# A change to a kernel

A Trainium2 kernel in raw Bass. Each change is traced through the code before it is run; then its result is given, and at the end why.

## The inputs

From the reference program:

~~~python
kernel_name = 'mk_gnn_preln_d1_gnn_r64_586c95'
~~~

The reference program's inputs, by name, type and shape:

~~~text
x: float32 [100000, 160]
src: int32 [25000]
dst: int32 [25000]
edge_attr_3: float32 [25000, 3]
edge_attr_64: float32 [25000, 64]
L0_gnn_W_skip0: float32 [64, 96]
L0_gnn_W_skip1: float32 [32, 32]
L0_gnn_W_nl0: float32 [64, 64]
L0_gnn_W_nl1: float32 [32, 32]
L0_gnn_W_fc1: float32 [64, 64]
L0_gnn_W_fc2: float32 [64, 224]
L0_gnn_W_out_s: float32 [96, 96]
L0_gnn_W_out_v: float32 [128, 32]
~~~

## The kernel

This version passes the check below. Parts that the changes do not touch are left out, as marked.

~~~python
from contextlib import ExitStack
import concourse.bass as bass
from concourse import mybir
ALU = mybir.AluOpType
ACT = mybir.ActivationFunctionType
F32 = mybir.dt.float32
F16 = mybir.dt.float16
BF16 = mybir.dt.bfloat16
I32 = mybir.dt.int32
AX_X = mybir.AxisListType.X
P = 128
EPS = 1e-5
def gnn_layer(nc, x, src, dst, edge_vec, edge_feat_t, w_skip0, w_skip1, w_nl0, w_nl1,
# ... lines 14 to 21 left out
    ET, NT = src.shape
    GE = 4
    NG = NT // GE
    EF = w_fc1.shape[0]
    assert NT % GE == 0 and NG % 2 == 0
# ... lines 27 to 32 left out
    NB = NM * BPM
    CAP = P // 2
    BR, BLOCK, BATCH = 20, 10, 5
    W_EVEN, W_ODD, SHARE, ROUND = 2.0 ** 4, 2.0 ** -12, 2.0 ** 16, 1.5 * 2.0 ** 23
    assert NT % BR == 0 and BR == 2 * BLOCK and BLOCK * ET < 2048 and ET * NT < 2 ** 15
# ... lines 38 to 41 left out
    messages = nc.dram_tensor("messages", (1 + ET * NT, MW), F32).ap()
    with ExitStack() as ctx:
        def sb(name, shape, dt=F32):
            return ctx.enter_context(nc.sbuf_tensor(name, shape, dt))
        def sem(name):
            return ctx.enter_context(nc.semaphore(name))
        ident = sb("ident", [P, P])
        tri_before = sb("tri_before", [ET, ET], F16)
        tri_rest = sb("tri_rest", [ET, ET], F16)
# ... lines 51 to 53 left out
        iota_slot = sb("iota_slot", [P, P], F16)
# ... lines 55 to 58 left out
        src_i = sb("src_i", [ET, NT], I32)
        dst_i = sb("dst_i", [P, NT], I32)
        row_i = sb("row_i", [ET, BLOCK], I32)
        tmp_a = sb("tmp_a", [ET, NT], I32)
        tmp_b = sb("tmp_b", [ET, NT], I32)
        tmp_c = sb("tmp_c", [ET, NT], I32)
        bin_of = sb("bin_of", [ET, NT])
        place_of = sb("place_of", [ET, NT, 2])
        odd = sb("odd", [ET, NT])
        weight = sb("weight", [ET, NT])
        first_slot = sb("first_slot", [ET, NT])
        rounder = sb("rounder", [ET, BATCH])
        unit = sb("unit", [ET, NT])
        unit_odd = sb("unit_odd", [ET, NT])
        sign = sb("sign", [ET, NT])
        row_no = sb("row_no", [ET, BLOCK])
        neg_row = sb("neg_row", [ET, BLOCK])
        part_i = sb("part_i", [P, 1], I32)
        unit_of_slot = sb("unit_of_slot", [P, 1])
        vec = sb("vec", [ET, NT, 3])
        vec_sq = sb("vec_sq", [ET, NT, 3])
        vec_d2 = sb("vec_d2", [ET, NT])
        vec_r = sb("vec_r", [ET, NT])
        vec_n = sb("vec_n", [ET, 2, NT])
        hat = sb("hat", [ET, NT, 4])
        slots_i = sb("slots_i", [P, NB], I32)
        tab_row = sb("tab_row", [P, 2, NB])
        empty = sb("empty", [P, 2, NB])
        whole = sb("whole", [ET, NB])
# ... lines 88 to 99 left out
        bin_hot = sb("bin_hot", [ET, BR, NB], F16)
        rank_junk = sb("rank_junk", [ET, 2, NB], BF16)
        rank = sb("rank", [ET, BR])
        both = sb("both", [ET, 2, BATCH])
        share = sb("share", [ET, 2, BATCH])
        evens = sb("evens", [ET, 2, BATCH])
        slot = sb("slot", [ET, BR])
        off_slot = sb("off_slot", [ET, 2, P])
        slot_v = sb("slot_v", [ET, BLOCK, P], F16)
# ... lines 109 to 113 left out
        U, XU = 4, 8
        LV = 16
        SEED = 1597463007.0
        xb = sb("xb", [P, XU, G, F])
# ... lines 118 to 147 left out
        NC = NT // RC
# ... lines 149 to 167 left out
        s_tab = sem("s_tab")
        s_sqrt = sem("s_sqrt")
        s_wready = sem("s_wready")
        s_row0 = sem("s_row0")
        s_held = sem("s_held")
        s_warm = sem("s_warm")
        b_hot = sem("b_hot")
        b_pre = sem("b_pre")
        b_rank = sem("b_rank")
        b_off = sem("b_off")
        b_slot = sem("b_slot")
        b_split = sem("b_split")
        b_share = sem("b_share")
        b_dec = sem("b_dec")
        b_empty = sem("b_empty")
        b_const = sem("b_const")
        b_tab = sem("b_tab")
        b_rows_sb = sem("b_rows_sb")
        b_most = sem("b_most")
# ... lines 187 to 192 stand in the diff
        e_f = [sem("e_f0"), sem("e_f1")]
        e_dot = sem("e_dot")
        e_cross = sem("e_cross")
        e_hu = sem("e_hu")
        e_fix = sem("e_fix")
        e_sums = sem("e_sums")
        e_var = sem("e_var")
        e_pw = sem("e_pw")
        e_ln = sem("e_ln")
        e_norm = sem("e_norm")
        e_t = sem("e_t")
        e_ht = sem("e_ht")
        e_h1 = sem("e_h1")
        e_hid = sem("e_hid")
        e_w = sem("e_w")
        e_wsb = sem("e_wsb")
        e_xs = sem("e_xs")
        e_px = sem("e_px")
        e_w4xv = sem("e_w4xv")
# ... lines 212 to 218 left out
        class Nodes:
            def __init__(self, name):
                self.x = [sem(f"{name}_x{u}") for u in range(XU)]
# ... lines 222 to 225 left out
                self.norm = sem(f"{name}_norm")
# ... lines 227 to 260 left out
        def wait(eng, s, value):
            if not (isinstance(value, int) and value <= 0):
                eng.wait_ge(s, value)
        def earlier(q, b, depth, per):
            return q // depth * per if isinstance(q, int) else (q - b) * (per // depth)
        def edge_tiles(eng, body):
            def round_b(q):
                for k in range(BR):
                    body(q * BR + k, k, q)
            round_b(0)
            with eng.Fori(1, NT // BR - 1) as q:
                round_b(q)
            round_b(NT // BR - 1)
        def tile_exists(t):
            return not isinstance(t, int) or 0 <= t < NT
        def groups(eng, body):
            loops = (NG - 3 - D) // D
# ... lines 278 to 282 left out
            for q in range(D * (loops + 1), NG + 3):
                body(q, q % D)
        def within(q):
            return not isinstance(q, int) or 0 <= q < NG
# ... lines 287 to 290 left out
        def macros(eng, body):
            full = (NM - 4 - XU) // XU
            for i in range(XU):
                body(i, i % XU)
            with eng.Fori(0, full) as r:
                for u in range(XU):
                    body(XU * r + (XU + u), u)
            for i in range(XU + XU * full, NM):
                body(i, i % XU)
        def macro_exists(i):
            return not isinstance(i, int) or 0 <= i < NM
        with ExitStack() as psum_ctx:
# ... lines 303 to 305 left out
            p_cnt = [bank[0][0:ET, 512 * j:512 * j + NB] for j in range(2)]
            p_tab = [bank[1][:, 0:NB], bank[2][:, 0:NB]]
# ... lines 308 to 316 left out
            def turned(p, t):
                return p_tt_odd if isinstance(p, int) and p == NG - 1 and t % 2 == 1 else p_tt
            def copies(p, t):
                return GE * p + t - 1 if isinstance(p, int) and p == NG - 1 and t > 0 else GE * p + t
# ... lines 321 to 324 left out
            def _(sp):
# ... lines 326 to 342 left out
                def load_f(q, c):
                    wait(sp, e_h1, q - 1)
                    sp.dma_start(ef[:, c, :], edge_feat_t[bass.ds(q * (2 * EF), 2 * EF), :]).then_inc(e_f[c], 16)
                load_f(0, 0)
                def round_e(q, b):
                    if within(q + 1):
                        load_f(q + 1, 1 - b % 2)
                    if isinstance(q, int) and q - 3 == NG - 1:
                        store_half(q - 3, 1 - b % 2, 0)
                        store_half(q - 3, 1 - b % 2, 1)
                    elif within(q - 3):
                        store_msgs(q - 3, 1 - b % 2)
                def nodes(n, every, parts=(*ROWS, ROOT, INDEX, OPEN, ROUNDS)):
# ... lines 356 to 361 left out
                    def store_o(i, u):
                        sp.wait_ge(n.res, i + 1)
                        if isinstance(i, int) and i == NM - 1:
# ... lines 365 to 369 left out
                    if OPEN in parts:
                        for i in range(XU):
# ... lines 372 to 374 left out
                    def round_n(i, u):
                        if macro_exists(i - 1):
                            store_o(i - 1, (u + 7) % XU)
                        if isinstance(i, int) and i + 7 == NM - 1:
                            load_last((u + 7) % XU)
                        elif macro_exists(i + 7) and macro_exists(i - 1):
                            load_x(i + 7, (u + 7) % XU)
# ... lines 382 to 389 left out
                    store_o(NM - 1, (NM - 1) % XU)
# ... lines 391 to 393 left out
                groups(sp, round_e)
                nodes(main, False, (ROUNDS,))
                sp.wait_ge(b_fin, 1)
                with sp.If(sp.value_load(most_i[0:1, 0:1]) > CAP):
                    nodes(redo, True)
            @block.gpsimd
            def _(pool):
                pool.memset(dst_i[:], 0).then_inc(s_pad, 1)
                pool.memset(neg_half[:], -0.5).then_inc(s_const, 1)
                pool.memset(ident[:], 0.0).then_inc(s_gp_steps, 1)
                pool.memset(tri_before[:], 0.0).then_inc(s_gp_steps, 1)
                pool.memset(tri_rest[:], 0.0).then_inc(s_gp_steps, 1)
                pool.iota(iota_i[:], pattern=[[1, 512]], base=0, channel_multiplier=0).then_inc(s_const, 1)
                pool.iota(row_i[:], pattern=[[ET, BLOCK]], base=1, channel_multiplier=1).then_inc(s_const, 1)
                pool.iota(part_i[:], pattern=[[0, 1]], base=0, channel_multiplier=1).then_inc(s_const, 1)
                pool.wait_ge(s_gp_steps, 3)
                pool.affine_select(out=ident[:], in_=ident[:], compare_op=ALU.not_equal, fill=1.0, base=0,
                                   pattern=[[-1, P]], channel_multiplier=1).then_inc(s_const, 1)
                pool.affine_select(out=tri_before[:], in_=tri_before[:], compare_op=ALU.is_ge, fill=1.0, base=0,
# ... lines 413 to 423 stand in the diff
                def scales(q, b):
                    pool.wait_ge(e_var, q + 1)
                    pool.tensor_tensor(e_rstd[:, b, :], e_sum[:, b, 4, :], neg_half[0:ET, 0:GE], ALU.pow).then_inc(e_pw, 1)
                gathers(0, 0)
                gathers(1, 1)
                def tile_b(t, k, q):
                    if k % BATCH == BATCH - 1:
                        n, b, first = BR // BATCH * q + k // BATCH, k // BATCH % 2, k - BATCH + 1
                        tiles = bass.ds(t - BATCH + 1, BATCH)
                        ranks = rank[:, first:k + 1]
                        pool.wait_ge(b_rank, t + 1)
                        wait(pool, b_slot, (BR - BR // BATCH) * (q - 1) + k - k // BATCH)
                        pool.tensor_tensor(both[:, b, :], ranks, unit[:, tiles], ALU.mult).then_inc(b_split, 1)
                        pool.tensor_tensor(share[:, b, :], ranks, unit_odd[:, tiles], ALU.mult).then_inc(b_share, 1)
                        pool.wait_ge(b_split, 4 * n + 1)
                        pool.tensor_tensor(evens[:, b, :], both[:, b, :], rounder[:], ALU.add).then_inc(b_split, 1)
                        pool.wait_ge(b_share, 2 * n + 1)
                        pool.tensor_tensor(share[:, b, :], share[:, b, :], first_slot[:, tiles], ALU.add).then_inc(b_share, 1)
                        pool.wait_ge(b_split, 4 * n + 2)
                        pool.tensor_tensor(evens[:, b, :], evens[:, b, :], rounder[:], ALU.subtract).then_inc(b_split, 1)
                        pool.wait_ge(b_split, 4 * n + 3)
                        pool.tensor_tensor(evens[:, b, :], evens[:, b, :], sign[:, tiles], ALU.mult).then_inc(b_split, 1)
                        pool.wait_ge(b_split, 4 * n + 4)
                        pool.wait_ge(b_share, 2 * n + 2)
                        pool.tensor_tensor(slot[:, first:k + 1], evens[:, b, :], share[:, b, :], ALU.add).then_inc(b_dec, 1)
                        r = k % BLOCK
                        wait(pool, b_tab, t - BLOCK + 1)
                        pool.wait_ge(b_dec, n + 1)
# ... lines 452 to 464 stand in the diff
                    if within(q + 2):
                        scales(q + 2, (b + 2) % D)
                    if within(q - 1):
                        p = q - 1
                        h = hat[:, bass.ds(p * GE, GE), :]
                        pool.wait_ge(e_w4xv, p + 1)
                        wait(pool, e_tp, p)
                        pool.tensor_tensor(cr_a[:, :, 0:2, :], w4xv[:, :, 1:3, :],
                                           h[:, :, 2:4].unsqueeze(3).to_broadcast((ET, GE, 2, V)), ALU.mult)
                        pool.tensor_tensor(cr_a[:, :, 2, :], w4xv[:, :, 0, :],
                                           h[:, :, 1:2].to_broadcast((ET, GE, V)), ALU.mult).then_inc(e_gp, 1)
                def nodes(n, every):
                    def fetch(i, u):
                        m = u % U
                        wait(pool, n.z, 2 * (i - U) + 2)
                        pool.wait_ge(n.idx, i + 1)
                        pool.sem_inc(s_held, 1)
                        for k in range(BPM):
                            pool.indirect_dma_start(mg[:, m, k, :], None, messages[:, :],
# ... lines 484 to 488 left out
                    def round_n(i, u):
                        if macro_exists(i + 2) and not every:
                            fetch(i + 2, (u + 2) % XU)
                    macros(pool, round_n)
                groups(pool, round_e)
                pool.wait_ge(b_fin, 1)
                pool.wait_ge(s_row0, 16)
                pool.wait_ge(e_st[0], 16 * (NG // 2))
                pool.wait_ge(e_st[1], 16 * (NG // 2 + 1))
                nodes(main, False)
                pool.wait_ge(b_fin, 1)
# ... lines 500 to 503 left out
            def _(dve):
# ... lines 505 to 517 left out
                def rows_of(q, b):
                    wait(dve, e_x[b], earlier(q, b, D, 64))
# ... lines 520 to 524 left out
                dve.tensor_copy(iota_slot[:], iota_i[:, 0:P])
# ... lines 526 to 533 left out
                link(dve.tensor_scalar(weight[:], odd[:], W_ODD - W_EVEN, W_EVEN, ALU.mult, ALU.add))
# ... lines 535 to 554 left out
                def stats_e(q, b):
                    dve.wait_ge(e_x[b], earlier(q, b, D, 64) + 64)
                    wait(dve, e_norm, q - D + 1)
                    layer_norm(xg[0:ET, b, :, :], e_stat[:, b, :, :], e_sum[:, b, :, :], e_sums, 3 * q, e_var)
                dve.memset(empty[:, 0, :], 0.0)
                link(dve.memset(empty[:, 1, :], 0.5))
                def bins_of(t, k):
                    wait(dve, b_tab, t - BR + 1)
                    dve.tensor_scalar(bin_hot[:, k, :], iota_bin[0:ET, :], bin_of[:, bass.ds(t, 1)],
                                      weight[:, bass.ds(t, 1)], ALU.is_equal, ALU.mult).then_inc(b_hot, 1)
                for t in range(4):
                    bins_of(t, t)
                dve.tensor_scalar(first_slot[:], odd[:], float(CAP), None, ALU.mult)
                dve.memset(rounder[:], ROUND)
                dve.tensor_scalar(unit[:], odd[:], 1.0 / W_ODD / W_EVEN - W_EVEN ** -2, W_EVEN ** -2, ALU.mult, ALU.add)
                dve.tensor_scalar(unit_odd[:], odd[:], SHARE / W_ODD / W_EVEN, None, ALU.mult)
                dve.tensor_scalar(sign[:], odd[:], -SHARE - 1.0, 1.0, ALU.mult, ALU.add)
                dve.tensor_copy(row_no[:], row_i[:])
                link(dve.tensor_copy(unit_of_slot[:], part_i[:]))
                dve.tensor_scalar(neg_row[:], row_no[:], -1.0, None, ALU.mult).then_inc(b_const, 1)
                link(dve.tensor_scalar(unit_of_slot[:], unit_of_slot[:], float(CAP), None, ALU.is_ge))
                link(dve.tensor_scalar(unit_of_slot[:], unit_of_slot[:], 1.0 / W_ODD - 1.0 / W_EVEN, 1.0 / W_EVEN,
# ... lines 577 to 582 left out
                dve.tensor_copy(place_of[:, :, 1], src_i[:])
                def tile_b(t, k, q):
                    if k % BLOCK == 3 and not (isinstance(t, int) and t < BR):
                        m = 2 * q + k // BLOCK - 2
                        r = k // BLOCK % 2
                        dve.wait_ge(b_tab, t - 13)
                        dve.scalar_tensor_tensor(out=empty[:, r, :], in0=p_tab[r], scalar=0.0, in1=empty[:, r, :],
                                                 op0=ALU.is_equal, op1=ALU.add).then_inc(b_empty, 1)
                    wait(dve, b_rank, t - 1)
                    wait(dve, b_dec, BR // BATCH * q + k // BATCH + 1 - BR // BATCH)
                    dve.wait_ge(b_pre, t + 1)
                    dve.tensor_tensor_reduce(out=rank_junk[:, k % 2, :], in0=bin_hot[:, k, :], in1=p_cnt[k % 2], scale=1.0,
                                             scalar=0.0, op0=ALU.mult, op1=ALU.add,
                                             accum_out=rank[:, k:k + 1]).then_inc(b_rank, 1)
                    if tile_exists(t + 4):
                        bins_of(t + 4, (k + 4) % BR)
                    if isinstance(t, int) and t == BATCH:
                        stats_e(0, 0)
                    if isinstance(t, int) and t == BLOCK + BATCH:
                        stats_e(1, 1)
# ... lines 603 to 616 stand in the diff
                dve.tensor_scalar(wo_u[S:2 * S, :], wo_u[S:2 * S, :], 3.0 ** 0.5 / 64.0, None, ALU.mult)
                dve.tensor_scalar(wo_u[0:V, :], wo_u[0:V, :], 1.0 / 64.0, None, ALU.mult)
                dve.tensor_scalar(wo_u[V:2 * V, :], wo_u[V:2 * V, :], 1.5 ** 0.5 / 64.0, None, ALU.mult)
                for j in range(2):
                    same, cross = slice(2 * V * j, 2 * V * j + V), slice(2 * V * j + V, 2 * V * j + 2 * V)
                    dve.tensor_scalar(wo_v[same, :], wo_v[same, :], 1.0 / 64.0, None, ALU.mult)
                    last = dve.tensor_scalar(wo_v[cross, :], wo_v[cross, :], 1.5 ** 0.5 / 64.0, None, ALU.mult)
# ... lines 624 to 635 stand in the diff
                        last = dve.scalar_tensor_tensor(out=tab_row[:, r, :], in0=empty[:, r, :], scalar=2.0 * BLOCK * ET,
                                                        in1=tab_row[:, r, :], op0=ALU.mult, op1=ALU.add)
# ... lines 638 to 646 stand in the diff
                    dve.reduce_max(most[:, 0:1], rest[:], AX_X)
                    dve.tensor_tensor(whole[:], whole[:], rest[:], ALU.subtract).then_inc(b_most, 1)
                    dve.wait_ge(b_most, 3)
                    dve.reduce_max(most[:, 1:2], whole[:], AX_X).then_inc(b_most, 1)
                    dve.wait_ge(b_most, 4)
                    dve.tensor_scalar(most[:, 2:3], most[:, 1:2], SHARE, None, ALU.mult).then_inc(b_most, 1)
                    dve.wait_ge(b_most, 5)
                    dve.tensor_tensor(most[:, 3:4], most[:, 0:1], most[:, 2:3], ALU.max).then_inc(b_most, 1)
                    dve.wait_ge(b_most, 6)
                    dve.tensor_copy(most_i[:], most[:, 3:4]).then_inc(b_fin, 1)
                def products(p, c):
                    w = w_sb[:, c, :, :]
                    h3 = hat[:, bass.ds(p * GE, GE), 0:3].unsqueeze(3)
                    h = hat[:, bass.ds(p * GE, GE), :]
                    dve.wait_ge(e_wsb, p + 1)
                    dve.wait_ge(e_xs, p + 1)
                    wait(dve, e_gp, p)
                    wait(dve, e_tp, p)
                    wait(dve, e_tt, GE * (p - 1))
# ... lines 666 to 690 left out
                def complete(p, c):
# ... lines 692 to 694 left out
                    wait(dve, e_fix, p)
# ... lines 696 to 707 left out
                                      h3, ALU.mult).then_inc(e_hu, 1)
                    dve.wait_ge(e_hu, p + 1 + j)
                    dve.tensor_tensor(v, v, hu[:, two, :, :], ALU.add)
                    dve.tensor_copy(msg[:, c, two, LOCAL:NODE + 1], place_of[:, bass.ds(p * GE + 2 * j, 2), :]
                                    ).then_inc(e_fix, 1)
                def round_e(q, b):
                    if within(q + 1):
                        shift_e(q + 1, (b + 1) % D)
                    if within(q + 2):
                        stats_e(q + 2, (b + 2) % D)
                    if within(q + 4):
                        rows_of(q + 4, b)
                    if isinstance(q, int) and q - 3 == NG - 1:
                        complete_half(q - 3, (b + 1) % 2, 0)
                        complete_half(q - 3, (b + 1) % 2, 1)
                        nodes(main, False, (ROOT,))
                    elif within(q - 3):
                        complete(q - 3, (b + 1) % 2)
                    if within(q - 1):
# ... lines 727 to 732 stand in the diff
                        nodes(main, False, (OPEN,))
                def nodes(n, every, parts=(*ROWS, ROOT, INDEX, OPEN, ROUNDS)):
                    def stats_n(i, u, first=0, last=G):
                        if first == 0:
                            dve.wait_ge(n.x[u], earlier(i, u, XU, 16) + 16)
                        for g in range(first, last):
                            done = dve.bn_stats(n_stat[:, u // U, u % U * G + g, :], xb[:, u, g, :])
                        if last == G and (u % U == U - 1 or isinstance(i, int) and i == NM - 1):
                            done.then_inc(n.root, 1)
                    def level(i, u):
                        return (i - u) * (LV // U) + u // U * LV
                    def spread(i, u):
                        b, base = u // U, level(i, u)
                        stat, sums = n_stat[:, b, :, :], n_sum[:, b, :, :]
                        dve.wait_ge(n.root, base + 1)
                        dve.tensor_tensor(sums[:, 0, :], stat[:, :, 1], stat[:, :, 4], ALU.subtract)
                        dve.tensor_tensor(sums[:, 1, :], stat[:, :, 2], stat[:, :, 5], ALU.add)
                        dve.tensor_tensor(sums[:, 2, :], stat[:, :, 1], stat[:, :, 4], ALU.add).then_inc(n.root, 1)
                    def squares(i, u):
# ... lines 752 to 767 left out
                    def seed(i, u):
                        b, base = u // U, level(i, u)
                        wait(dve, n.norm, 2 * (i - U))
# ... lines 771 to 793 left out
                    def hot_n(i, u, half):
                        m = u % U
                        if half == 0:
                            dve.wait_ge(n.g[m], earlier(i, m, U, 64) + 64)
                            wait(dve, n.z, 2 * (i - 2) + 2)
                        bins = slice(2 * half, 2 * half + 2)
                        made = dve.tensor_tensor(hot[:, u % 2, bins, :], iota_local[:].unsqueeze(1).to_broadcast((P, 2, P)),
                                                 mg[:, m, bins, LOCAL:LOCAL + 1].to_broadcast((P, 2, P)), ALU.is_equal)
                        if half == 1:
                            made.then_inc(n.hot, 1)
                    def gate(i, u, h):
                        if h == 0:
                            wait(dve, n.st[u % U], earlier(i, u % U, U, 16))
# ... lines 807 to 819 left out
                    def places(i):
                        def chunk(k, b):
                            c = i * NC + k
                            dve.wait_ge(r_m[b], (c + (2 if b == 0 else 1)) // 2 * 16 if isinstance(c, int)
# ... lines 824 to 827 left out
                            for t in range(RC):
                                m = c * RC + t
                                dve.wait_ge(r_used, m - 1 + CREDIT)
                                dve.tensor_scalar(key_hot[:, t % 2, :], iota_key[:], rel[:, b, t:t + 1], None,
                                                  ALU.is_equal).then_inc(n.hot, 1)
                        chunks(dve, chunk)
                        dve.tensor_scalar(macro_base[:], macro_base[:], float(MN), None, ALU.add).then_inc(r_base, 1)
# ... lines 835 to 849 left out
                    if OPEN in parts:
                        for r in range(U, XU):
# ... lines 852 to 857 left out
                    def round_n(i, u):
                        before, after = (u + 7) % XU, (u + 1) % XU
                        j, w = i + 2, (u + 2) % XU
                        extract = u % U == 2 and macro_exists(j)
                        s, v = i + 6, (u + 6) % XU
                        measure = macro_exists(s) and macro_exists(i - 2)
                        if macro_exists(i - 1):
# ... lines 865 to 869 left out
                        if macro_exists(i - 1):
# ... lines 871 to 873 left out
                        if macro_exists(i + 1) and not every:
# ... lines 875 to 878 left out
                        elif extract:
# ... lines 880 to 907 left out
                        elif measure:
# ... lines 909 to 915 left out
                    gate(NM - 1, (NM - 1) % XU, 1)
                    residual(NM - 1, (NM - 1) % XU)
                groups(dve, round_e)
                nodes(main, False, (ROUNDS,))
                dve.wait_ge(b_fin, 1)
                with dve.If(dve.value_load(most_i[0:1, 0:1]) > CAP):
                    dve.wait_ge(r_iota, 1)
                    for g in range(2):
                        dve.tensor_scalar(iota_key[:, 512 * g:512 * g + 512], iota_i[0:ET, :], float(4 * g), None, ALU.add)
                    dve.memset(macro_base[:], 0.0).then_inc(r_key, 1)
                    dve.wait_ge(r_key, 1)
                    nodes(redo, True)
            @block.scalar
            def _(act):
                act.wait_ge(s_tab, 1)
                act.activation(vec_r[:], vec_d2[:], ACT.Sqrt).then_inc(s_sqrt, 1)
                def norm_e(q, b, tiles):
                    act.wait_ge(e_ln, q + 1)
                    wait(act, e_t, q - 1)
                    for t in tiles:
                        last = act.activation(hn[:, b % 2, :, t], xg[0:ET, b, t, :], ACT.Relu,
                                              bias=e_bias[:, b, t:t + 1], scale=e_rstd[:, b, t:t + 1])
                    if GE - 1 in tiles:
# ... lines 939 to 945 stand in the diff
                                       scale=-1.0).then_inc(b_off, 1)
                        wait(act, b_tab, t - BLOCK + 1)
                        act.wait_ge(b_off, done + 1)
                        r = k % BLOCK
                        act.activation(slot_v[:, r, :], off_slot[:, s, :], ACT.Relu, bias=row_no[:, r:r + 1],
                                       scale=neg_row[:, r:r + 1]).then_inc(b_slot, 1)
                    if isinstance(t, int) and t == BR - 1:
                        norm_e(0, 0, range(GE))
                edge_tiles(act, tile_b)
                act.wait_ge(b_tab, NT)
                for r in range(2):
                    last = act.activation(tab_row[:, r, :], p_tab[r], ACT.Copy, scale=unit_of_slot[:, 0:1])
                last.then_inc(b_rows_sb, 1)
                def round_e(q, b):
                    c = b % 2
                    def take(t):
                        p = q - 2
                        if within(p):
                            act.wait_ge(e_tt, GE * p + t + 1)
                            wait(act, e_m, GE * p + t - 1)
                            act.activation(tpt[:, t % 2, :], turned(p, t), ACT.Copy).then_inc(e_ttsb, 1)
                    def put(p, c, j):
                        if within(p):
                            act.wait_ge(e_m, GE * p + 2 * j + 2)
                            if j == 0:
                                wait(act, e_st[c], earlier(p, c, 2, 16))
                            act.activation(msg[:, c, 2 * j:2 * j + 2, :], p_m, ACT.Copy).then_inc(e_msb, 1)
                    if within(q):
                        act.wait_ge(e_t, q + 1)
                        wait(act, e_xs, q - 1)
# ... lines 976 to 978 left out
                    if within(q):
                        act.wait_ge(e_h1, q + 1)
                        wait(act, e_w, q)
# ... lines 982 to 990 left out
                    if within(q):
                        act.wait_ge(e_w, q + 1)
                        wait(act, e_tp, q - 1)
                        act.activation(w_sb[:, c, :, :], p_w, ACT.Copy).then_inc(e_wsb, 1)
                    if isinstance(q, int) and q == NG - 6:
                        nodes(main, False, (INDEX,))
                    if isinstance(q, int) and q == NG + 2:
                        nodes(main, False, (OPEN,))
                def nodes(n, every, parts=(*ROWS, ROOT, INDEX, OPEN, ROUNDS)):
                    def norm(i, u, h, tiles=range(4)):
                        if 0 in tiles:
                            act.wait_ge(n.ln, i - u % U + U)
                            wait(act, n.t, 2 * (i - 2) + h + 1)
                        for t in tiles:
                            c = u % U * G + 4 * h + t
                            last = act.activation(nn[:, u % 2, h, :, t], xb[:, u, 4 * h + t, :], ACT.Relu,
                                                  bias=n_bias[:, u // U, c:c + 1], scale=n_rstd[:, u // U, c:c + 1])
                        if 3 in tiles:
                            last.then_inc(n.norm, 1)
                    def evacuate(i, h):
                        act.wait_ge(n.t, 2 * i + h + 1)
                        wait(act, n.z, 2 * i + h - 1)
                        act.activation(nt[:, h, :], q_t[h], ACT.Relu).then_inc(n.ht, 1)
                    def gates(i, u, h):
                        if h == 0:
                            wait(act, n.st[u % U], earlier(i, u % U, U, 16))
                        act.wait_ge(n.z, 2 * i + h + 1)
                        wait(act, n.mul, 2 * i + h - 1)
                        act.activation(sg[:, h, :, :], q_z[h][:, :, S:SG], ACT.Tanh, scale=0.5).then_inc(n.sg, 1)
                        act.activation(ob[:, u % U, 4 * h:4 * h + 4, 0:S], q_z[h][:, :, 0:S], ACT.Silu).then_inc(n.fs, 1)
                    def rows_of(i, u):
                        m = u % U
# ... lines 1023 to 1029 stand in the diff
                        if not every:
                            act.activation(warm[:], ones[:], ACT.Silu).then_inc(s_warm, 1)
                        norm(0, 0, 0)
                        norm(0, 0, 1)
                    if ROUNDS not in parts:
# ... lines 1035 to 1050 stand in the diff
                            rows_of(i + 4, (u + 4) % XU)
                    macros(act, round_n)
                    gates(NM - 1, (NM - 1) % XU, 1)
                groups(act, round_e)
                nodes(main, False, (ROUNDS,))
                act.wait_ge(b_fin, 1)
                with act.If(act.value_load(most_i[0:1, 0:1]) > CAP):
                    nodes(redo, True)
            @block.tensor
            def _(pe):
                pe.wait_ge(b_hot, 1)
                for o in (*p_cnt, *p_tab):
                    pe.matmul(o, zeros_h[0:ET, 0:o.shape[0]], zeros_h[0:ET, :], start=True, stop=False,
                              skip_group_check=True)
                def count(k, tri, of, stop=False):
                    return pe.matmul(p_cnt[k % 2], tri[:], bin_hot[:, of % BR, :], start=False, stop=stop,
                                     skip_group_check=True)
                def table(t, k, q):
                    if k % BLOCK == 0:
# ... lines 1070 to 1075 stand in the diff
                    pe.matmul(p_tab[k // BLOCK % 2], slot_v[:, k % BLOCK, :], bin_hot[:, k, :], start=False, stop=closing,
                              skip_group_check=True).then_inc(b_tab, 1)
                count(0, tri_before, 0).then_inc(b_pre, 1)
                pe.wait_ge(b_hot, 2)
                count(1, ones_h, 0)
                count(1, tri_before, 1).then_inc(b_pre, 1)
                def tile_b(t, k, q):
# ... lines 1083 to 1089 stand in the diff
                    if tile_exists(t - BLOCK):
                        table(t - BLOCK, (k - BLOCK) % BR, q if k >= BLOCK else q - 1)
# ... lines 1092 to 1098 stand in the diff
                def turn_rows(q, c):
                    pe.wait_ge(e_norm, q + 1)
                    wait(pe, e_ht, q)
                    wait(pe, e_hid, q)
                    for t in range(GE):
                        pe.transpose(p_t[:, t, :], hn[:, c, 0:P, t], idt)
                    pe.transpose(p_t[:, GE, :], hn[:, c, P:F, :], idt).then_inc(e_t, 1)
                turn_rows(0, 0)
                def round_e(q, b):
                    p, c = q - 2, b % 2
                    def turn(t, p=p, c=c):
                        if not within(p):
                            return
                        if t == 0:
                            pe.wait_ge(e_tp, p + 1)
                        wait(pe, e_ttsb, copies(p, t))
                        for i in range(3):
                            last = pe.transpose(turned(p, t)[:, i * ET:(i + 1) * ET], tp[:, c, t, TURN[i]:TURN[i] + P], idt)
                        last.then_inc(e_tt, 1)
                    def project(t):
                        if not within(p):
                            return
                        pe.wait_ge(e_ttsb, GE * p + t + 1)
                        if isinstance(p, int) and p + t == 0:
                            pe.wait_ge(s_wready, 1)
                        if t % 2 == 0:
                            wait(pe, e_msb, 2 * p + t // 2)
                        a = tpt[:, t % 2, :]
                        pe.matmul(p_m[:, t % 2, 0:SG], a[0:SG, 0:ET], wo_s[:], start=(t % 2 == 0), stop=True,
                                  skip_group_check=True)
                        pe.matmul(p_m[:, t % 2, SG:SG + 2 * V], a[:, ET:2 * ET], wo_v[:], start=False, stop=True,
                                  skip_group_check=True)
                        last = pe.matmul(p_m[:, t % 2, SG + 2 * V:Z + V], a[:, 2 * ET:3 * ET], wo_u[:],
                                         start=False, stop=True, skip_group_check=True)
                        last.then_inc(e_m, 1)
                    def weights(tiles):
# ... lines 1135 to 1140 stand in the diff
                            part = slice(EF * (t // 2), EF * (t // 2) + EF)
                            last = pe.matmul(p_w[:, t, :], hid[part, t % 2 * ET:(t % 2 + 1) * ET], wfc2[part, :],
                                             start=True, stop=True)
                        if GE - 1 in tiles:
                            last.then_inc(e_w, 1)
                    if within(q):
                        pe.wait_ge(e_f[c], earlier(q, c, 2, 16) + 16)
                        pe.wait_ge(e_ht, q + 1)
                        pe.matmul(p_h, wfc1[:], ef[:, c, :], start=True, stop=True).then_inc(e_h1, 1)
                    turn(1)
                    project(0)
                    weights((0, 2))
                    turn(2)
                    project(1)
                    weights((1, 3))
                    turn(3)
                    project(2)
                    if within(q + 1):
                        turn_rows(q + 1, 1 - c)
                    project(3)
                    turn(0, p + 1, 1 - c)
                    if within(q):
                        wait(pe, e_px, q)
# ... lines 1164 to 1173 left out
                pe.wait_ge(e_msb, 2 * NG)
                def nodes(n, every):
                    def turn(i, u, h):
                        pe.wait_ge(n.norm, 2 * i + h + 1)
                        wait(pe, n.ht, 2 * i + h - 1)
# ... lines 1179 to 1181 left out
                    def skip(i, h):
                        z = q_z[h]
                        pe.wait_ge(n.ht, 2 * i + h + 1)
                        wait(pe, n.mul, 2 * i + h - 1)
# ... lines 1186 to 1214 left out
                    def round_n(i, u):
                        opens = isinstance(i, int) and i == 0
# ... lines 1217 to 1220 left out
                        if macro_exists(i + 1):
                            turn(i + 1, (u + 1) % XU, 0)
# ... lines 1223 to 1231 left out
                pe.wait_ge(b_fin, 1)
# ... lines 1233 to 1268 left out
~~~

## The check

Each version is built for the chip and then run in the instruction-level simulator with its race detector on. The run must end, and the outputs must be finite and agree with the reference within bounds. A version can fail by a data race, a semaphore race, a deadlock, NaN or inf, wrong values, a read of memory that it has not written, or a refusal by the build. The simulator fills memory that was never written with NaN and refuses most reads of bytes that still belong to an earlier tile.

## Change 1, to the kernel above

~~~diff
--- before.py
+++ after.py
@@ -187,6 +187,7 @@
         b_fin = sem("b_fin")
         b_free = sem("b_free")
         b_last = sem("b_last")
+        b_fill = sem("b_fill")
         b_table = sem("b_table")
         e_idx = sem("e_idx")
         e_x = [sem(f"e_x{b}") for b in range(D)]
@@ -413,11 +414,11 @@
                                    pattern=[[-1, ET]], channel_multiplier=1).then_inc(s_const, 1)
                 pool.affine_select(out=tri_rest[:], in_=tri_rest[:], compare_op=ALU.is_gt, fill=1.0, base=0,
                                    pattern=[[1, ET]], channel_multiplier=-1).then_inc(s_const, 1)
-                def gathers(q, b):
+                def gathers(q, b, tiles=range(GE)):
                     wait(pool, e_norm, q - D + 1)
                     pool.wait_ge(e_idx, q + 1)
                     pool.sem_inc(s_held, 1)
-                    for t in range(GE):
+                    for t in tiles:
                         pool.indirect_dma_start(xg[:, b, t, :], None, x[:, :],
                                                 bass.IndirectOffsetOnAxis(ap=dst_g[:, b, t:t + 1], axis=0)
                                                 ).then_inc(e_x[b], 16)
@@ -452,13 +453,15 @@
                         pool.sem_inc(s_held, 1)
                         pool.tensor_scalar(slot_v[:, r, :], iota_slot[0:ET, :], slot[:, k:k + 1], row_no[:, r:r + 1],
                                            ALU.is_equal, ALU.mult).then_inc(b_last, 1)
+                        if isinstance(t, int) and t >= NT - BR and t < NT - 1:
+                            first, end = ((0, 1), (1, 2), (2, 4))[k // BATCH]
+                            gathers(2, 2, range(first, end))
                     if isinstance(t, int) and t == BLOCK:
                         scales(0, 0)
                     if isinstance(t, int) and t == BR - 1:
                         scales(1, 1)
                 pool.wait_ge(b_const, 1)
                 edge_tiles(pool, tile_b)
-                gathers(2, 2)
                 def round_e(q, b):
                     if within(q + 3):
                         gathers(q + 3, (b + 3) % D)
@@ -603,14 +606,26 @@
                     if isinstance(t, int) and t == BR - 1:
                         shift_e(0, 0)
                 edge_tiles(dve, tile_b)
+                dve.wait_ge(b_pre, NT + 1)
+                dve.tensor_scalar(whole[:], p_cnt[(NT - 1) % 2], 1.0 / W_EVEN, None, ALU.mult).then_inc(b_free, 1)
                 dve.wait_ge(s_sqrt, 1)
                 link(dve.reciprocal(vec_r[:], vec_r[:]))
+                dve.wait_ge(b_dec, NT // BATCH)
+                wait(dve, b_tab, NT - BLOCK - 1)
+                for r in range(BLOCK - BATCH, BLOCK - 1):
+                    k = BR - BLOCK + r
+                    dve.tensor_scalar(slot_v[:, r, :], iota_slot[0:ET, :], slot[:, k:k + 1], row_no[:, r:r + 1],
+                                      ALU.is_equal, ALU.mult).then_inc(b_fill, 1)
                 link(dve.tensor_tensor(vec_n[:, 0, :], vec_r[:], vec_d2[:], ALU.mult))
                 link(dve.tensor_tensor(vec_n[:, 1, :], vec_n[:, 0, :], vec_r[:], ALU.mult))
                 link(dve.tensor_scalar(vec_n[:, 0, :], vec_n[:, 1, :], -0.5, 1.5, ALU.mult, ALU.add))
                 link(dve.tensor_tensor(vec_r[:], vec_r[:], vec_n[:, 0, :], ALU.mult))
                 link(dve.tensor_tensor(hat[:, :, 0:3], vec[:], vec_r[:, :].unsqueeze(2).to_broadcast((ET, NT, 3)), ALU.mult))
                 dve.tensor_copy(hat[:, :, 3], hat[:, :, 0]).then_inc(s_tab, 1)
+                dve.wait_ge(b_rows_sb, 1)
+                for r in range(2):
+                    dve.scalar_tensor_tensor(out=empty[:, r, :], in0=p_tab[r], scalar=0.0, in1=empty[:, r, :],
+                                             op0=ALU.is_gt, op1=ALU.mult).then_inc(b_free, 1)
                 dve.wait_ge(s_tab, 2)
                 dve.wait_ge(s_w, 16 * len(weight_loads))
                 dve.tensor_scalar(wo_s[:], wo_s[:], 1.0 / 32.0, None, ALU.mult)
@@ -624,12 +639,6 @@
                 dve.tensor_scalar(wsk_a[:, SG:F], wsk_a[:, SG:F], 0.5, None, ALU.mult)
                 last = dve.tensor_scalar(wsk_z[:], wsk_z[:], 0.5, None, ALU.mult)
                 last.then_inc(s_wready, 1)
-                dve.wait_ge(b_tab, NT)
-                dve.tensor_scalar(whole[:], p_cnt[(NT - 1) % 2], 1.0 / W_EVEN, None, ALU.mult).then_inc(b_free, 1)
-                dve.wait_ge(b_rows_sb, 1)
-                for r in range(2):
-                    dve.scalar_tensor_tensor(out=empty[:, r, :], in0=p_tab[r], scalar=0.0, in1=empty[:, r, :],
-                                             op0=ALU.is_gt, op1=ALU.mult).then_inc(b_free, 1)
                 def table():
                     dve.wait_ge(b_free, 3)
                     for r in range(2):
@@ -638,9 +647,10 @@
                     last.then_inc(b_table, 1)
                     dve.wait_ge(b_table, 1)
                     dve.tensor_tensor(empty[:, 0, :], tab_row[:, 0, :], tab_row[:, 1, :], ALU.add).then_inc(b_table, 1)
+                    dve.wait_ge(b_table, 2)
+                    dve.tensor_scalar(slots_i[:], empty[:, 0, :], float(ET * NT), None, ALU.min).then_inc(b_table, 1)
+                def largest():
                     dve.tensor_scalar(rest[:], whole[:], ROUND, None, ALU.add).then_inc(b_most, 1)
-                    dve.wait_ge(b_table, 2)
-                    dve.tensor_scalar(slots_i[:], empty[:, 0, :], float(ET * NT), None, ALU.min)
                     dve.wait_ge(b_most, 1)
                     dve.tensor_scalar(rest[:], rest[:], ROUND, None, ALU.subtract).then_inc(b_most, 1)
                     dve.wait_ge(b_most, 2)
@@ -727,6 +737,8 @@
                         products(q - 1, (b + 1) % 2)
                     if isinstance(q, int) and q == 0:
                         table()
+                    if isinstance(q, int) and q == NG + 1:
+                        largest()
                     if isinstance(q, int) and q in (NG - 6, NG - 4, NG - 2, NG):
                         nodes(main, False, (ROWS[(q - NG + 6) // 2],))
                     if isinstance(q, int) and q == NG + 2:
@@ -939,7 +951,7 @@
                         last.then_inc(e_norm, 1)
                 act.wait_ge(b_const, 1)
                 def tile_b(t, k, q):
-                    if k % BATCH < BATCH - 1:
+                    if k % BATCH < BATCH - 1 and not (isinstance(t, int) and t >= NT - BATCH):
                         done, s = (BR - BR // BATCH) * q + k - k // BATCH, (k - k // BATCH) % 2
                         act.wait_ge(b_dec, BR // BATCH * q + k // BATCH + 1)
                         act.activation(off_slot[:, s, :], iota_slot[0:ET, :], ACT.Abs, bias=slot[:, k:k + 1],
@@ -1023,7 +1035,7 @@
                         wait(act, n.g[m], earlier(i, m, U, 64))
                         act.activation(slot_m[:, m, :], slots_i[:, bass.ds(i * BPM, BPM)], ACT.Copy).then_inc(n.idx, 1)
                     if INDEX in parts and not every:
-                        act.wait_ge(b_fin, 1)
+                        act.wait_ge(b_table, 3)
                         for i in range(U):
                             rows_of(i, i)
                     if OPEN in parts:
@@ -1035,16 +1047,16 @@
                         return
                     evacuate(0, 0)
                     def round_n(i, u):
+                        if macro_exists(i - 1):
+                            gates(i - 1, (u + 7) % XU, 1)
                         if macro_exists(i + 1):
                             norm(i + 1, (u + 1) % XU, 0, (0, 1))
-                        if macro_exists(i - 1):
-                            gates(i - 1, (u + 7) % XU, 1)
                         evacuate(i, 1)
                         if macro_exists(i + 1):
                             norm(i + 1, (u + 1) % XU, 0, (2, 3))
-                            norm(i + 1, (u + 1) % XU, 1, (0, 1))
                         gates(i, u, 0)
                         if macro_exists(i + 1):
+                            norm(i + 1, (u + 1) % XU, 1, (0, 1))
                             evacuate(i + 1, 0)
                             norm(i + 1, (u + 1) % XU, 1, (2, 3))
                         if macro_exists(i + 4) and not every:
@@ -1070,6 +1082,8 @@
                         wait(pe, b_empty, 2 * q + k // BLOCK - 1)
                     if k % BATCH == BATCH - 1:
                         pe.wait_ge(b_last, BR // BATCH * q + k // BATCH + 1)
+                    elif isinstance(t, int) and t >= NT - BATCH:
+                        pe.wait_ge(b_fill, k % BATCH + 1)
                     else:
                         pe.wait_ge(b_slot, (BR - BR // BATCH) * q + k - k // BATCH + 1)
                     closing = isinstance(t, int) and t >= NT - 2 * BLOCK and k % BLOCK == BLOCK - 1
@@ -1083,7 +1097,9 @@
                     if tile_exists(t + 2):
                         pe.wait_ge(b_hot, t + 3)
                     pe.wait_ge(b_rank, t + 1)
-                    count(k, tri_rest, k, not tile_exists(t + 2))
+                    total = count(k, tri_rest, k, not tile_exists(t + 2))
+                    if isinstance(t, int) and t == NT - 1:
+                        total.then_inc(b_pre, 1)
                     if tile_exists(t + 2):
                         count(k, ones_h, k + 1)
                         count(k, tri_before, k + 2).then_inc(b_pre, 1)
@@ -1092,7 +1108,7 @@
                 edge_tiles(pe, tile_b)
                 for t in range(NT - BLOCK, NT):
                     table(t, t % BR, t // BR)
-                pe.wait_ge(b_free, 3)
+                pe.wait_ge(b_free, 1)
                 pe.wait_ge(s_w, 16 * len(weight_loads))
                 idt = ident[0:ET, 0:ET]
                 TURN = (0, SG, SG + P)
@@ -1135,6 +1151,8 @@
                         if not within(q):
                             return
                         if 0 in tiles:
+                            if isinstance(q, int) and q == 0:
+                                pe.wait_ge(b_free, 3)
                             pe.wait_ge(e_hid, q + 1)
                             wait(pe, e_wsb, q)
                         for t in tiles:
~~~

### Trace

1. Hunks in order.
 - New semaphore `b_fill`.
 - Pool `gathers` takes `tiles`. `gathers(2, 2)` leaves the point after `edge_tiles` and goes into the last round of `tile_b` in three pieces (`xg[:, 2]`, `dst_g[:, 2]`, `e_x[2]`, `s_held`).
 - DVE: `whole` moves up behind `b_pre >= NT + 1`; four `slot_v` rows are now filled by DVE (`b_fill`); the two `empty` operations move up.
 - `table()` is split: `slots_i` increments `b_table`, and `largest()` runs at `q == NG + 1`.
 - ScalarE skips the last four `slot_v` tiles, INDEX waits `b_table` 3, and node rounds are reordered.
 - PE: `b_fill` in `table`, an extra `b_pre`, and `b_free` 3 split into 1 and a later 3.

2. Gather pieces. The new lines stand under `k % BATCH == BATCH - 1`, so k is 4, 9, 14, 19, and `t < NT - 1` drops 19. `k // BATCH` gives 0, 1, 2, hence ranges (0,1), (1,2), (2,4): each of the four tiles once. `e_x[2]` receives 4 × 16 = 64, and `stats_e` waits `earlier + 64`, the full sum, so no partial count is consumed. Rebinding `first` comes after `slot[:, first:k + 1]` and nothing later in that call uses it.

3. Can the earlier `pool.wait_ge(e_idx, 3)` hang the edge stage? DVE refills slot b in rounds with `rows_of(q + 4, b)`, so group 2's indices must come before round 0. The printed DVE code from `bins_of` through `edge_tiles` and up to round 0 has no `rows_of` where the old order could have needed it, apart from left-out stretches. The rest of its definition and the lines just after it, before `edge_tiles`, are left out; that is where the first calls must sit. Within the printed lines nothing makes `e_idx` 3 depend on Pool's last batches. `s_held` rises more often; no printed wait uses it.

4. The count behind `whole`. `b_pre` gets 1 from `count(0, tri_before, 0)`, 1 from tile 1, and one for each t with t + 2 < NT, which is NT − 2. That makes NT. The new `total.then_inc` at t = NT − 1 makes NT + 1. The last `tile_b` on DVE waits only for NT, and PE waits `b_rank >= NT` before `total`, so there is no cycle. `total` is the last matmul into `p_cnt[(NT-1) % 2]`, and the Trainium skill's tensor engine page says matmuls complete in program order. The value of `whole` is therefore the old one. Later tables go to `p_tab`, in other banks.

5. Index check of the fill. `range(BLOCK - BATCH, BLOCK - 1)` is r = 5..8, k = 10 + r = 15..18. PE for t >= NT − 5 with k = 15..18 waits `k % BATCH + 1` = 1..4, in the order DVE increments. k = 19 still uses `b_last`. ScalarE skips exactly t = NT − 5..NT − 2. The highest remaining `b_slot` wait is at k = 13: 16q + 13 − 2 + 1 = 16q + 12. ScalarE's last-round production is 12 tiles, so it is met.

6. Pool's own `b_slot` wait at k = 19 is 16(q − 1) + 19 − 3 = 16q, already reached when the previous round is through. No wait was stranded by the missing four increments.

7. Are the bytes of `slot_v[:, 5..8]` free? Their previous tiles are NT − 15..NT − 12. `wait(dve, b_tab, NT - BLOCK - 1)` is NT − 11, meaning tables 0..NT − 12 are complete. PE issues table NT − 12 in `tile_b` of t = NT − 2, ahead of anything needing `b_fill`. ScalarE's earlier writes were already ordered by `b_slot` into those matmuls. `slot[:, 15:19]` is ready at `b_dec` = NT / 5, which follows Pool's final add. Both waits can be met: the last `b_dec` needs `b_rank` NT, which precedes on DVE.

8. Does DVE compute the same rows? ScalarE computes Relu(row − row·|slot − iota|), which for integer slots is row where equal and 0 elsewhere. DVE computes `is_equal` times `row_no`, the form Pool already uses for k = 4, 9, 14, 19. Both pointer scalars are fp32 and so share a dtype, as the vector engine page demands of two scalars, and all operands are SBUF starting at partition 0. `row_no` and `iota_slot` are DVE's own early writes, many linked operations before.

9. Moved `empty` operations. They wait `b_rows_sb`; ScalarE gives that after `b_tab >= NT` and after reading both `p_tab` banks. PE's final tables need `b_fill` and `b_last`, and the fill sits before this wait on DVE. Chain: fill, tables, ScalarE read, DVE read; no cycle. ScalarE and DVE do not read the banks together. The last `b_empty` value is 2q, which PE waits at table NT − 10 (k = 10), so the in-place read of `empty` is ordered through PE and ScalarE.

10. PSUM reuse under `pe.wait_ge(b_free, 1)`. Value 1 comes from `whole`, so `p_cnt` may be overwritten. The `rank` reads were covered by `b_rank >= NT`. Before the `b_free` 3 wait in `weights` at q = 0, PE issues only `turn_rows(0, 0)` into `p_t` and one matmul into `p_h`; `turn` and `project` return because p = −2. `p_w` and all later targets come after value 3. The question is whether `p_t` or `p_h` lies in `bank[1]` or `bank[2]`, still being read by ScalarE and DVE. The lines giving those placements are left out, so this stays open. `p_cnt` shows `bank[0]` spanning at least two 2 KiB banks, so that shape could hold the five transposes of `p_t`; this is only consistent with the placement of the new wait.

11. Does the delayed `b_free` 3 block? It needs ScalarE's `tab_row` copies, which need only PE's already issued tables. ScalarE reaches them after `norm_e(0, 0)`, inside the edge stage. No cycle.

12. `table()`. `b_table` goes 1 (`tab_row`), 2 (`empty` sum), 3 (`slots_i`). ScalarE's INDEX waits 3, which is the completion of the `slots_i` write itself, so its copy is ordered without `b_fin`. `table()` still waits `b_free` 3, which also covers `whole`.

13. `largest()`. `b_most` goes 1, 2, then 3 from `whole - rest`, 4, 5, 6, each awaited in turn, as before. It runs at `q == NG + 1`, inside the unrolled tail (`range(..., NG + 3)`). Can somebody wait `b_fin` before that and starve DVE? Printed waits on SP, Pool, PE and ScalarE stand after their groups; INDEX at NG − 6 no longer uses `b_fin`. DVE's round NG + 1 needs only edge-group work. `most_i` is read after `b_fin`.

14. ScalarE node reorder. `n.norm` increments only with tile 3. For h = 0 that was already after `gates(i - 1, 1)`, and for h = 1 already after `gates(i, 0)`. So every published increment (`n.norm`, `n.ht`, `n.sg`, `n.fs`, `n.idx`) keeps its relative order; only silent halves and their waits shift. For h = 1, the `n.ln` and `n.t >= 2i` waits still precede its first `nn` write. No new cycle arises.

15. Weighing. Counts, slot lifetimes and engine orders close. The riskiest new access is PE's first PSUM writes after `b_free` 1. `p_w` is closed by `pe.wait_ge(b_free, 3)`; `p_t` and `p_h` rest on unprinted placement, and a bank conflict there would be the first fault. No printed line shows one, so the forecast is a pass.

Verdict before the run: it passes the check (chance of passing: 82 in 100).

### Result

The version passed the check.

## Why change 1 passed

A near version failed with a semaphore race:

~~~text
SemaphoreRace: DVE (I-3709) increments semaphore 117:b_slot from 156 to 157 and is not ordered after PE (I-12649)'s wait for it >= 153, which can be met by Activation (I-9856) (incremented it to 153) and also by this update: on hardware the wait may pass after either.
~~~

From that version to this one:

~~~diff
--- before.py
+++ after.py
@@ -188,4 +188,5 @@
         b_free = sem("b_free")
         b_last = sem("b_last")
+        b_fill = sem("b_fill")
         b_table = sem("b_table")
         e_idx = sem("e_idx")
@@ -615,5 +616,5 @@
                     k = BR - BLOCK + r
                     dve.tensor_scalar(slot_v[:, r, :], iota_slot[0:ET, :], slot[:, k:k + 1], row_no[:, r:r + 1],
-                                      ALU.is_equal, ALU.mult).then_inc(b_slot, 1)
+                                      ALU.is_equal, ALU.mult).then_inc(b_fill, 1)
                 link(dve.tensor_tensor(vec_n[:, 0, :], vec_r[:], vec_d2[:], ALU.mult))
                 link(dve.tensor_tensor(vec_n[:, 1, :], vec_n[:, 0, :], vec_r[:], ALU.mult))
@@ -1082,4 +1083,6 @@
                     if k % BATCH == BATCH - 1:
                         pe.wait_ge(b_last, BR // BATCH * q + k // BATCH + 1)
+                    elif isinstance(t, int) and t >= NT - BATCH:
+                        pe.wait_ge(b_fill, k % BATCH + 1)
                     else:
                         pe.wait_ge(b_slot, (BR - BR // BATCH) * q + k - k // BATCH + 1)
~~~

The fragile place is the hand-over of the last four ScalarE `slot_v` rows to DVE. The message fixes `NT` at 200: ScalarE now raises `b_slot` to 156, which is 16·9 + 12, and DVE would have raised it from 156 to 160. PE's wait for 153 is the one for k = 10 of the last round, tile 190.

Between its last `tile_b` and its fill the printed DVE waits are `b_pre` 201, which PE raises in tile 199 ahead of table 189; `s_sqrt` 1, which ScalarE raises before its edge tiles; `b_dec` 40; and, by `wait(dve, b_tab, NT - BLOCK - 1)`, 189 finished tables, that is tiles 0 to 188. Tile 188 needed `b_slot` 152. Nothing makes DVE wait for ScalarE's increments 153 to 156 or for PE's wait at 153. On a shared `b_slot` a DVE increment could therefore satisfy 153 before ScalarE had written tile 190's row, and PE could multiply a stale `slot_v` row. This is the pair the message names.

Here the fill does `.then_inc(b_fill, 1)` and PE does `pe.wait_ge(b_fill, k % BATCH + 1)`, so DVE alone raises `b_fill` and ScalarE alone raises `b_slot`. The deciding rule stands behind the message: a wait may not be reachable by an increment that is ordered neither after it nor after the increments that it counted. Lifetime is separate: rows 5 to 8 last served tiles 185 to 188, which the `b_tab` wait covers.

The trace in hindsight. Steps 5 and 7 decided it: `b_fill` is raised by DVE in the order PE waits, and the old rows are finished. Step 5 matched the counts but never asked what one shared semaphore would do, so it closed the risk without naming it. Recounted, `16q + 12` is 156 at q = 9, and the `b_tab` wait of 189 covers tiles 0 to 188. Steps 3 and 10 rested on left-out lines: the first `rows_of` calls, and the placement of `p_t` and `p_h`. The pass settles both doubts for the simulator; a chip was not run.

To carry over. When part of a buffer's filling moves to a second engine, check whether its increments share a semaphore with the first engine's, and whether, for every earlier wait on that count, the wait or the increments that it counts are ordered before the second engine's first increment; otherwise a separate semaphore or an added wait is needed.
